# A change to a kernel

A Trainium2 kernel in Tile. Each change is traced through the code before it is run; then its result is given, and at the end why.

## The inputs

From the reference program:

~~~python
kernel_name = 'mk_gps_d2_gnn_r16_9b443a'
~~~

The reference program's inputs, by name, type and shape:

~~~text
x: float32 [625, 1024]
src: int32 [10000]
dst: int32 [10000]
L0_gnn_rms_w: float32 [1024]
L0_gnn_W_down: float32 [1024, 256]
L0_gnn_Wl: float32 [256, 256]
L0_gnn_Wr: float32 [256, 256]
L0_gnn_att: float32 [4, 64]
L0_gnn_W_up: float32 [256, 1024]
L0_mix_W_q: float32 [1024, 1024]
L0_mix_b_q: float32 [1024]
L0_mix_W_k: float32 [1024, 1024]
L0_mix_b_k: float32 [1024]
L0_mix_W_v: float32 [1024, 1024]
L0_mix_b_v: float32 [1024]
L0_mix_W_o: float32 [1024, 1024]
L0_mix_b_o: float32 [1024]
L0_ffn_w_gate: float32 [256, 1024]
L0_ffn_w_up: float32 [256, 1024]
L0_ffn_w_down: float32 [1024, 256]
L1_gnn_W_self0: float32 [1024, 1024]
L1_gnn_W_neigh0: float32 [1024, 1024]
L1_gnn_b0: float32 [1024]
L1_gnn_W_self1: float32 [1024, 1024]
L1_gnn_W_neigh1: float32 [1024, 1024]
L1_gnn_b1: float32 [1024]
L1_mix_Wq: float32 [1024, 1024]
L1_mix_bq: float32 [1024]
L1_mix_Wk: float32 [1024, 1024]
L1_mix_bk: float32 [1024]
L1_mix_Wv: float32 [1024, 1024]
L1_mix_bv: float32 [1024]
L1_mix_Wo: float32 [1024, 1024]
L1_mix_bo: float32 [1024]
L1_ffn_g1: float32 [1024]
L1_ffn_g2: float32 [1024]
L1_ffn_Wq: float32 [1024, 1024]
L1_ffn_Wkc: float32 [256, 1024]
L1_ffn_Wvc: float32 [256, 1024]
L1_ffn_Wo: float32 [1024, 1024]
L1_ffn_Wr: float32 [8, 1024]
L1_ffn_expert_bias: float32 [8]
L1_ffn_sW1: float32 [1024, 1024]
L1_ffn_sW2: float32 [1024, 1024]
L1_ffn_sW3: float32 [1024, 1024]
L1_ffn_eW1: float32 [8, 1024, 1024]
L1_ffn_eW2: float32 [8, 1024, 1024]
L1_ffn_eW3: float32 [8, 1024, 1024]
~~~

## The kernel

This version passes the check below.

~~~python
from contextlib import ExitStack
import concourse.bass as bass
import concourse.tile as tile
from concourse import mybir
from concourse.masks import make_identity
from concourse._compat import with_exitstack
FP = mybir.dt.float32
BF = mybir.dt.bfloat16
HF = mybir.dt.float16
I32 = mybir.dt.int32
AF = mybir.ActivationFunctionType
ALU = mybir.AluOpType
AX = mybir.AxisListType
PSUM = bass.MemoryType.PSUM
DRAM = bass.MemoryType.DRAM
N = 625
NT = 5
P = 125
NP = 626
HN = 313
E = 10000
ET = E // P
D = 1024
KC = D // 128
NE = 8
MAGIC = 12582912.0
FAR = -1.0e30
@with_exitstack
def gps_kernel(ctx: ExitStack, tc: tile.TileContext, w: dict, out: bass.AP):
    nc = tc.nc
    const = ctx.enter_context(tc.tile_pool(name="const", bufs=1))
    psum = ctx.enter_context(tc.tile_pool(name="psum", bufs=2, space=PSUM))
    dram = ctx.enter_context(tc.tile_pool(name="dram", bufs=1, space=DRAM))
    def ps1(name):
        return psum.tile([128, 512], FP, tag="ps1", name=name, bufs=2)
    def ps2(name):
        return psum.tile([128, 2, 512], FP, tag="ps2", name=name, bufs=3)
    x = const.tile([P, NT, D], FP, name="x")
    nc.sync.dma_start(out=x, in_=w["x"].rearrange("(t p) d -> p t d", p=P))
    ident = const.tile([128, 128], FP, name="ident")
    make_identity(nc, ident)
    eps_ln = const.tile([128, 1], FP, name="eps_ln")
    nc.vector.memset(eps_ln, 1e-5)
    eps_6 = const.tile([128, 1], FP, name="eps_6")
    nc.vector.memset(eps_6, 1e-6)
    blockmask = const.tile([128, 128], FP, name="blockmask")
    nc.vector.memset(blockmask, 0.0)
    nc.vector.memset(blockmask[0:64, 0:64], 1.0)
    nc.vector.memset(blockmask[64:128, 64:128], 1.0)
    turn = [0]
    def copy(dst, src):
        turn[0] ^= 1
        if turn[0]:
            nc.vector.tensor_copy(dst, src)
        else:
            nc.scalar.activation(dst, src, AF.Copy)
    def rows(pool, src, lo, n, tag, bufs=2):
        t = pool.tile([P, n], FP, tag=tag, name=tag, bufs=bufs)
        nc.sync.dma_start(out=t, in_=src[:, lo:lo + n].to_broadcast([P, n]))
        return t
    class Half:
        def __init__(self, pool, src, c):
            v = src.rearrange("(k p) n -> p k n", p=128)
            self.parts = []
            for i in range(2):
                t = pool.tile([128, 4, 512], FP, tag="w", name="w")
                nc.sync.dma_start(out=t, in_=v[:, 4 * i:4 * i + 4, c * 512:(c + 1) * 512])
                self.parts.append(t)
        def __call__(self, k, lo=0, n=512):
            return self.parts[k // 4][:, k % 4, lo:lo + n]
    def group(dst, pairs):
        for i, (lhsT, rhs) in enumerate(pairs):
            nc.tensor.matmul(dst, lhsT=lhsT, rhs=rhs, start=(i == 0), stop=(i == len(pairs) - 1))
    def feat(name, pairs):
        p = ps2(name)
        for h in range(2):
            group(p[:, h, :HN], [(a, b[:, h * HN:(h + 1) * HN]) for a, b in pairs])
        return p[:, :, :HN]
    def halves(ap):
        return ap.rearrange("p (h n) -> p h n", h=2)
    def nodes(t):
        return slice(t * P, (t + 1) * P)
    def pad(T):
        nc.vector.memset(T[:, :, N:NP], 0.0)
    def transpose_in(T, t, src, finish=None):
        for h in range(2):
            p = ps1("ptr").rearrange("p (c n) -> p c n", c=4)
            for c in range(4):
                k = 4 * h + c
                nc.tensor.transpose(p[:, c, :P], src[:, k * 128:(k + 1) * 128], ident[:P, :P])
            dst = T[:, 4 * h:4 * h + 4, nodes(t)]
            if finish is None:
                copy(dst, p[:, :, :P])
            else:
                finish(dst, p[:, :, :P], h)
    def norm_stats(pool):
        mv = pool.tile([P, NT, 2], FP, name="mv")
        for t in range(NT):
            st = pool.tile([P, 2, 6], FP, tag="st", name="st", bufs=2)
            for h in range(2):
                nc.vector.bn_stats(st[:, h, :], x[:, t, h * 512:(h + 1) * 512])
            nc.vector.bn_aggr(mv[:, t, :], st)
        rstd = pool.tile([P, NT], FP, name="rstd")
        nc.scalar.activation(rstd, mv[:, :, 1], AF.Sqrt, bias=eps_ln[:P], scale=1.0)
        nc.vector.reciprocal(rstd, rstd)
        return mv, rstd
    def normed(dst, t, stats):
        mv, rstd = stats
        nc.vector.tensor_scalar(dst, x[:, t, :], mv[:, t, 0:1], rstd[:, t:t + 1],
                                op0=ALU.subtract, op1=ALU.mult)
    def rms(dst, src, scratch):
        nc.scalar.activation(scratch, src, AF.Square, accum_out=dst)
        nc.scalar.activation(dst, dst, AF.Sqrt, bias=eps_6[:P], scale=1.0 / D)
        nc.vector.reciprocal(dst, dst)
    def linear_attention(pool, wpool, mid, xnT, oT, Wq, bq, Wk, bk, Wv, bv):
        bq_t = pool.tile([128, KC], FP, name="bq_t")
        nc.sync.dma_start(out=bq_t, in_=bq)
        for c in range(2):
            wk, wv = Half(wpool, Wk, c), Half(wpool, Wv, c)
            bk_t = rows(pool, bk, c * 512, 512, "bk_t")
            bv_t = rows(pool, bv, c * 512, 512, "bv_t")
            kf = mid([P, NT, 512], "kf")
            v = mid([P, NT, 4, 129], "v")
            nc.vector.memset(v[:, :, :, 128:129], 1.0)
            for t in range(NT):
                pk = ps1("pk")
                group(pk[:P], [(xnT[:, k, nodes(t)], wk(k)) for k in range(KC)])
                kb = pool.tile([P, 512], FP, tag="kb", name="kb", bufs=2)
                nc.vector.tensor_tensor(kb, pk[:P], bk_t, op=ALU.add)
                ke = pool.tile([P, 512], FP, tag="ke", name="ke", bufs=2)
                nc.scalar.activation(ke, kb, AF.Exp)
                nc.scalar.activation(kb, kb, AF.Relu)
                nc.vector.scalar_tensor_tensor(kf[:, t, :], ke, 1.0, kb, op0=ALU.min, op1=ALU.add)
                pv = ps1("pv")
                group(pv[:P], [(xnT[:, k, nodes(t)], wv(k)) for k in range(KC)])
                nc.vector.tensor_tensor(v[:, t, :, 0:128],
                                        pv[:P].rearrange("p (a b) -> p a b", a=4),
                                        bv_t.rearrange("p (a b) -> p a b", a=4), op=ALU.add)
            kv = pool.tile([128, 4, 256], FP, tag="kv", name="kv", bufs=1)
            for a in range(4):
                pkv = ps1("pkv")
                group(pkv[:, :129], [(kf[:, t, a * 128:(a + 1) * 128], v[:, t, a, :])
                                     for t in range(NT)])
                nc.vector.tensor_tensor(kv[:, a, 0:128], pkv[:, 0:128], blockmask, op=ALU.mult)
                ks = pool.tile([128, 1], FP, tag="ks", name="ks", bufs=2)
                nc.vector.tensor_copy(ks, pkv[:, 128:129])
                nc.vector.tensor_scalar(kv[:, a, 128:256], blockmask, ks, None, op0=ALU.mult)
            wq = Half(wpool, Wq, c)
            for a in range(4):
                m = 4 * c + a
                pq = feat("pq", [(wq(k, a * 128, 128), xnT[:, k, :]) for k in range(KC)])
                qe = pool.tile([128, NP], FP, tag="qe", name="qe", bufs=2)
                nc.scalar.activation(halves(qe), pq, AF.Exp, bias=bq_t[:, m:m + 1])
                qf = pool.tile([128, NP], FP, tag="qf", name="qf", bufs=2)
                nc.scalar.activation(halves(qf), pq, AF.Relu, bias=bq_t[:, m:m + 1])
                nc.vector.scalar_tensor_tensor(qf, qe, 1.0, qf, op0=ALU.min, op1=ALU.add)
                pd = feat("pd", [(kv[:, a, 128:256], qf)])
                z = pool.tile([128, NP], FP, tag="qe", name="z", bufs=2)
                nc.vector.tensor_scalar(halves(z), pd, 1e-6, None, op0=ALU.add)
                nc.vector.reciprocal(z, z)
                po = feat("po", [(kv[:, a, 0:128], qf)])
                nc.vector.tensor_tensor(halves(oT[:, m, :]), po, halves(z), op=ALU.mult)
    graph = ctx.enter_context(ExitStack())
    gpool = graph.enter_context(tc.tile_pool(name="graph", bufs=1))
    CT = gpool.tile([P, NT, NP], FP, name="CT")
    with ExitStack() as st0:
        pool = st0.enter_context(tc.tile_pool(name="l0", bufs=1))
        wpool = st0.enter_context(tc.tile_pool(name="l0w", bufs=4))
        big = st0.enter_context(tc.tile_pool(name="l0b", bufs=2))
        midp = st0.enter_context(tc.tile_pool(name="l0m", bufs=3))
        def mid(shape, name):
            return midp.tile(shape, FP, tag="mid", name=name)
        si = pool.tile([P, ET], I32, name="si")
        di = pool.tile([P, ET], I32, name="di")
        nc.scalar.dma_start(out=si, in_=w["src"])
        nc.scalar.dma_start(out=di, in_=w["dst"])
        sf = pool.tile([P, ET], FP, name="sf")
        df = pool.tile([P, ET], FP, name="df")
        nc.vector.tensor_copy(sf, si)
        nc.vector.tensor_copy(df, di)
        at = pool.tile([P, ET + NT], I32, name="at")
        nc.vector.scalar_tensor_tensor(at[:, :ET], df, float(N), sf, op0=ALU.mult, op1=ALU.add)
        ids = pool.tile([P, NT], FP, name="ids")
        nc.gpsimd.iota(ids, pattern=[[P, NT]], base=0, channel_multiplier=1,
                       allow_small_or_imprecise_dtypes=True)
        nc.vector.tensor_scalar(at[:, ET:], ids, float(N + 1), None, op0=ALU.mult)
        places = pool.tile([P, NP], HF, name="places")
        nc.gpsimd.iota(places, pattern=[[1, NP]], base=0, channel_multiplier=0,
                       allow_small_or_imprecise_dtypes=True)
        scores = dram.tile([N * N, 4], FP, name="scores")
        far = mid([P, 4 * N], "far")
        nc.gpsimd.memset(far, FAR)
        sview = scores.rearrange("(t p s) h -> t p (s h)", t=NT, p=P)
        for t in range(NT):
            nc.scalar.dma_start(out=sview[t], in_=far)
        stats = norm_stats(pool)
        xnT = big.tile([128, KC, NP], FP, tag="big", name="xnT")
        pad(xnT)
        r0 = pool.tile([P, NT], FP, name="r0")
        for t in range(NT):
            xn = midp.tile([P, 2, D], FP, tag="mid", name="xn")
            normed(xn[:, 0, :], t, stats)
            rms(r0[:, t:t + 1], xn[:, 0, :], xn[:, 1, :])
            transpose_in(xnT, t, xn[:, 0, :])
        wd = wpool.tile([128, KC, 256], FP, tag="w", name="wd")
        nc.sync.dma_start(out=wd, in_=w["W_down"].rearrange("(k p) n -> p k n", p=128))
        rw = pool.tile([128, KC], FP, name="rw")
        nc.sync.dma_start(out=rw, in_=w["rms_w"])
        nc.vector.tensor_tensor(wd, wd, rw.unsqueeze(2).to_broadcast([128, KC, 256]), op=ALU.mult)
        wlr = wpool.tile([128, 2, 512], FP, tag="w", name="wlr")
        nc.sync.dma_start(out=wlr[:, :, 0:256], in_=w["gat_Wl"].rearrange("(k p) n -> p k n", p=128))
        nc.sync.dma_start(out=wlr[:, :, 256:512], in_=w["gat_Wr"].rearrange("(k p) n -> p k n", p=128))
        att = pool.tile([P, 256], FP, name="att")
        nc.sync.dma_start(out=att, in_=w["att"].to_broadcast([P, 256]))
        xlr = mid([P, NT, 512], "xlr")
        xl1 = pool.tile([P, NT, 4, 65], FP, name="xl1")
        nc.vector.memset(xl1[:, :, :, 64:65], 1.0)
        xl_d = dram.tile([N, 256], FP, name="xl_d")
        xr_d = dram.tile([N, 256], FP, name="xr_d")
        for t in range(NT):
            pd = ps1("pxd")
            group(pd[:P, :256], [(xnT[:, k, nodes(t)], wd[:, k, :]) for k in range(KC)])
            xd = pool.tile([P, 256], FP, tag="xd", name="xd", bufs=2)
            nc.vector.tensor_scalar(xd, pd[:P, :256], r0[:, t:t + 1], None, op0=ALU.mult)
            pt = ps1("pxdT").rearrange("p (c n) -> p c n", c=4)
            for c in range(2):
                nc.tensor.transpose(pt[:, c, :P], xd[:, c * 128:(c + 1) * 128], ident[:P, :P])
            xdT = pool.tile([128, 2, P], FP, tag="xdT", name="xdT", bufs=2)
            copy(xdT, pt[:, 0:2, :P])
            pl = ps1("plr")
            group(pl[:P], [(xdT[:, k, :], wlr[:, k, :]) for k in range(2)])
            copy(xlr[:, t, :], pl[:P])
            nc.vector.tensor_copy(xl1[:, t, :, 0:64],
                                  xlr[:, t, 0:256].rearrange("p (h e) -> p h e", h=4))
        nc.scalar.dma_start(out=xl_d.rearrange("(t p) e -> p t e", p=P), in_=xlr[:, :, 0:256])
        nc.scalar.dma_start(out=xr_d.rearrange("(t p) e -> p t e", p=P), in_=xlr[:, :, 256:512])
        es = pool.tile([P, ET + NT, 4], FP, name="es")
        def score(m, lo, n):
            nc.vector.scalar_tensor_tensor(m, m, 0.2, m, op0=ALU.mult, op1=ALU.max)
            nc.vector.tensor_tensor(m, m, att.unsqueeze(1).to_broadcast([P, n, 256]), op=ALU.mult)
            nc.vector.tensor_reduce(es[:, lo:lo + n, :], m.rearrange("p t (h e) -> p t h e", h=4),
                                    AX.X, ALU.add)
            for t in range(lo, lo + n):
                nc.gpsimd.indirect_dma_start(
                    out=scores[:, :], out_offset=bass.IndirectOffsetOnAxis(ap=at[:, t:t + 1], axis=0),
                    in_=es[:, t, :], in_offset=None)
        G = 4
        for g in range(0, ET, G):
            a = pool.tile([P, G, 256], FP, tag="ga", name="ga", bufs=2)
            b = pool.tile([P, G, 256], FP, tag="gb", name="gb", bufs=2)
            for j in range(G):
                nc.gpsimd.indirect_dma_start(
                    out=a[:, j, :], out_offset=None, in_=xl_d[:, :],
                    in_offset=bass.IndirectOffsetOnAxis(ap=si[:, g + j:g + j + 1], axis=0))
                nc.gpsimd.indirect_dma_start(
                    out=b[:, j, :], out_offset=None, in_=xr_d[:, :],
                    in_offset=bass.IndirectOffsetOnAxis(ap=di[:, g + j:g + j + 1], axis=0))
            nc.vector.tensor_tensor(a, a, b, op=ALU.add)
            score(a, g, G)
        for t in range(NT):
            m = pool.tile([P, 1, 256], FP, tag="xd", name="gs", bufs=2)
            nc.vector.tensor_tensor(m[:, 0, :], xlr[:, t, 0:256], xlr[:, t, 256:512], op=ALU.add)
            score(m, ET + t, 1)
        for lo in range(0, NT, 2):
            n = min(2, NT - lo)
            pc = [ps2("pct") for _ in range(n)]
            for t in range(ET):
                od = pool.tile([P, NP], BF, tag="od", name="od", bufs=2)
                nc.vector.tensor_scalar(od, places, df[:, t:t + 1], None, op0=ALU.is_equal)
                os = pool.tile([P, 2 * P], BF, tag="os", name="os", bufs=2)
                nc.vector.tensor_scalar(os[:, :n * P], places[:, lo * P:(lo + n) * P],
                                        sf[:, t:t + 1], None, op0=ALU.is_equal)
                for j in range(n):
                    for h in range(2):
                        nc.tensor.matmul(pc[j][:P, h, :HN], lhsT=os[:, nodes(j)],
                                         rhs=od[:, h * HN:(h + 1) * HN],
                                         start=(t == 0), stop=(t == ET - 1))
            for j in range(n):
                copy(halves(CT[:, lo + j, :]), pc[j][:P, :, :HN])
        for t in range(NT):
            nc.vector.tensor_tensor(CT[:, t, nodes(t)], CT[:, t, nodes(t)], ident[:P, :P], op=ALU.add)
        oT = big.tile([128, KC, NP], FP, tag="big", name="oT")
        linear_attention(pool, wpool, mid, xnT, oT, w["L0_Wq"], w["L0_bq"], w["L0_Wk"], w["L0_bk"],
                         w["L0_Wv"], w["L0_bv"])
        goT = pool.tile([128, 2, N], FP, name="goT")
        for t in range(NT):
            sc = mid([P, N, 4], "sc")
            nc.scalar.dma_start(out=sc.rearrange("p s h -> p (s h)"), in_=sview[t])
            mx = pool.tile([P, 4], FP, tag="mx", name="mx", bufs=2)
            nc.vector.tensor_reduce(mx, sc.rearrange("p s h -> p h s"), AX.X, ALU.max)
            nc.vector.tensor_scalar(mx, mx, -1.0, None, op0=ALU.mult)
            ex = mid([P, 4, N], "ex")
            for h in range(4):
                nc.scalar.activation(ex[:, h, :], sc[:, :, h], AF.Exp, bias=mx[:, h:h + 1], scale=1.0)
            pT = mid([P, NT, 4, P], "pT")
            for s in range(NT):
                pp = ps1("pexT").rearrange("p (h n) -> p h n", h=4)
                for h in range(4):
                    nc.tensor.transpose(pp[:P, h, :P], ex[:, h, nodes(s)], ident[:P, :P])
                nc.vector.tensor_tensor(pT[:, s], pp[:P, :, :P],
                                        CT[:, s, nodes(t)].unsqueeze(1).to_broadcast([P, 4, P]),
                                        op=ALU.mult)
            pg = ps1("pg")
            pg4 = pg[:, :260].rearrange("p (h e) -> p h e", h=4)
            for h in range(4):
                group(pg4[:P, h, :], [(pT[:, s, h, :], xl1[:, s, h, :]) for s in range(NT)])
            den = pool.tile([P, 4], FP, tag="den", name="den", bufs=2)
            nc.vector.tensor_scalar(den, pg4[:P, :, 64], 1e-16, None, op0=ALU.add)
            nc.vector.reciprocal(den, den)
            go = pool.tile([P, 4, 64], FP, tag="go", name="go", bufs=2)
            nc.vector.tensor_tensor(go, pg4[:P, :, 0:64],
                                    den.unsqueeze(2).to_broadcast([P, 4, 64]), op=ALU.mult)
            pt = ps1("pgoT").rearrange("p (c n) -> p c n", c=4)
            for c in range(2):
                nc.tensor.transpose(pt[:, c, :P], go.rearrange("p h e -> p (h e)")[:, c * 128:(c + 1) * 128],
                                    ident[:P, :P])
            copy(goT[:, :, nodes(t)], pt[:, 0:2, :P])
        for c in range(2):
            bo_t = rows(pool, w["L0_bo"], c * 512, 512, "bk_t")
            wo = Half(wpool, w["L0_Wo"], c)
            wu = wpool.tile([128, 2, 512], FP, tag="w", name="wu")
            nc.sync.dma_start(out=wu, in_=w["W_up"].rearrange("(k p) n -> p k n", p=128)[:, :, c * 512:(c + 1) * 512])
            for t in range(NT):
                xc = x[:, t, c * 512:(c + 1) * 512]
                nc.gpsimd.tensor_tensor(xc, xc, bo_t, op=ALU.add)
                pp = ps1("px1")
                group(pp[:P], [(oT[:, k, nodes(t)], wo(k)) for k in range(KC)]
                      + [(goT[:, k, nodes(t)], wu[:, k, :]) for k in range(2)])
                nc.vector.tensor_tensor(xc, pp[:P], xc, op=ALU.add)
    with ExitStack() as st1:
        pool = st1.enter_context(tc.tile_pool(name="q0", bufs=1))
        wgu = pool.tile([128, KC, 512], FP, name="wgu")
        nc.sync.dma_start(out=wgu[:, :, 0:256], in_=w["w_gate"].rearrange("(k p) n -> p k n", p=128))
        nc.sync.dma_start(out=wgu[:, :, 256:512], in_=w["w_up"].rearrange("(k p) n -> p k n", p=128))
        wdn = pool.tile([128, 2, D], FP, name="wdn")
        nc.sync.dma_start(out=wdn, in_=w["w_down"].rearrange("(k p) n -> p k n", p=128))
        part = pool.tile([128, 3], FP, name="part")
        views = [wgu[:, :, 0:256], wgu[:, :, 256:512], wdn]
        for i, v in enumerate(views):
            nc.vector.tensor_reduce(part[:, i:i + 1], v, AX.XY, ALU.add, apply_absolute_value=True)
        mean1 = pool.tile([128, 128], FP, name="mean1")
        nc.vector.memset(mean1, 1.0 / (256 * D))
        pm = ps1("pm")
        group(pm[:, 0:3], [(mean1, part)])
        wmean = pool.tile([128, 3], FP, name="wmean")
        nc.vector.tensor_scalar(wmean, pm[:, 0:3], 1e-5, None, op0=ALU.max)
        wscale = pool.tile([128, 3], FP, name="wscale")
        nc.vector.reciprocal(wscale, wmean)
        for i, v in enumerate(views):
            nc.vector.tensor_scalar(v, v, wscale[:, i:i + 1], 1.0, op0=ALU.mult, op1=ALU.min)
            nc.vector.tensor_scalar(v, v, -1.0, MAGIC, op0=ALU.max, op1=ALU.add)
            nc.vector.tensor_scalar(v, v, MAGIC, None, op0=ALU.subtract)
        def quantise(dst, src, r, tag):
            nc.vector.tensor_reduce(r, src, AX.X, ALU.max, apply_absolute_value=True)
            nc.vector.tensor_scalar(r, r, 1e-5, None, op0=ALU.max)
            s = pool.tile([P, 1], FP, tag=tag, name=tag, bufs=2)
            nc.vector.reciprocal(s, r)
            nc.vector.tensor_scalar(s, s, 127.0, None, op0=ALU.mult)
            nc.vector.tensor_scalar(r, r, 1.0 / 127.0, None, op0=ALU.mult)
            nc.vector.tensor_scalar(dst, src, s, 127.0, op0=ALU.mult, op1=ALU.min)
            nc.vector.tensor_scalar(dst, dst, -128.0, MAGIC, op0=ALU.max, op1=ALU.add)
        def unmagic(dst, src, h=0):
            nc.vector.tensor_scalar(dst, src, MAGIC, None, op0=ALU.subtract)
        stats = norm_stats(pool)
        qT = pool.tile([128, KC, N], FP, name="qT")
        rx = pool.tile([P, NT], FP, name="rx")
        rh = pool.tile([P, NT], FP, name="rh")
        for t in range(NT):
            xn = pool.tile([P, D], FP, tag="xn", name="xn", bufs=2)
            normed(xn, t, stats)
            quantise(xn, xn, rx[:, t:t + 1], "sx")
            transpose_in(qT, t, xn, unmagic)
        for t in range(NT):
            pgu = ps1("pgu")
            group(pgu[:P], [(qT[:, k, nodes(t)], wgu[:, k, :]) for k in range(KC)])
            rgu = pool.tile([P, 2], FP, tag="rgu", name="rgu", bufs=2)
            nc.vector.tensor_scalar(rgu, wmean[:P, 0:2], rx[:, t:t + 1], None, op0=ALU.mult)
            sg = pool.tile([P, 256], FP, tag="sg", name="sg", bufs=2)
            nc.scalar.activation(sg, pgu[:P, 0:256], AF.Sigmoid, scale=rgu[:, 0:1])
            nc.vector.scalar_tensor_tensor(sg, pgu[:P, 0:256], rgu[:, 0:1], sg, op0=ALU.mult, op1=ALU.mult)
            nc.vector.scalar_tensor_tensor(sg, pgu[:P, 256:512], rgu[:, 1:2], sg, op0=ALU.mult, op1=ALU.mult)
            quantise(sg, sg, rh[:, t:t + 1], "sh")
            pt = ps1("phT").rearrange("p (c n) -> p c n", c=4)
            for c in range(2):
                nc.tensor.transpose(pt[:, c, :P], sg[:, c * 128:(c + 1) * 128], ident[:P, :P])
            hT = pool.tile([128, 2, P], FP, tag="hT", name="hT", bufs=2)
            unmagic(hT, pt[:, 0:2, :P])
            rd = pool.tile([P, 1], FP, tag="rd", name="rd", bufs=2)
            nc.vector.tensor_scalar(rd, wmean[:P, 2:3], rh[:, t:t + 1], None, op0=ALU.mult)
            for c in range(2):
                pp = ps1("pdn")
                group(pp[:P], [(hT[:, k, :], wdn[:, k, c * 512:(c + 1) * 512]) for k in range(2)])
                xc = x[:, t, c * 512:(c + 1) * 512]
                nc.vector.scalar_tensor_tensor(xc, pp[:P], rd, xc, op0=ALU.mult, op1=ALU.add)
    with ExitStack() as st2:
        pool = st2.enter_context(tc.tile_pool(name="l1", bufs=1))
        wpool = st2.enter_context(tc.tile_pool(name="l1w", bufs=4))
        big = st2.enter_context(tc.tile_pool(name="l1b", bufs=4))
        midp = st2.enter_context(tc.tile_pool(name="l1m", bufs=2))
        def mid(shape, name):
            return midp.tile(shape, FP, tag="mid", name=name)
        def bigT(name):
            return big.tile([128, KC, NP], FP, tag="big", name=name)
        ones = pool.tile([P, P], FP, name="ones")
        nc.vector.memset(ones, 1.0)
        for t in range(NT):
            nc.vector.tensor_tensor(CT[:, t, nodes(t)], CT[:, t, nodes(t)], ident[:P, :P], op=ALU.subtract)
        pdeg = ps2("pdeg")
        for h in range(2):
            group(pdeg[:P, h, :HN], [(ones, CT[:, s, h * HN:(h + 1) * HN]) for s in range(NT)])
        dinv = pool.tile([P, NP], FP, name="dinv")
        nc.vector.tensor_scalar(halves(dinv), pdeg[:P, :, :HN], 1.0, None, op0=ALU.max)
        nc.vector.reciprocal(dinv, dinv)
        for s in range(NT):
            nc.vector.tensor_tensor(CT[:, s, :], CT[:, s, :], dinv, op=ALU.mult)
        b0_t = pool.tile([128, KC], FP, name="b0_t")
        nc.sync.dma_start(out=b0_t, in_=w["b0"])
        stats = norm_stats(pool)
        xn = big.tile([P, NT, D], FP, tag="big", name="xn", padded_shape=[P, NT, D])
        xnT = bigT("xnT")
        pad(xnT)
        for t in range(NT):
            normed(xn[:, t, :], t, stats)
            transpose_in(xnT, t, xn[:, t, :])
        meanT = bigT("meanT")
        for k in range(KC):
            pa = feat("pa", [(xn[:, s, k * 128:(k + 1) * 128], CT[:, s, :]) for s in range(NT)])
            copy(halves(meanT[:, k, :]), pa)
        hT = bigT("hT")
        for c in range(2):
            ws, wn = Half(wpool, w["W_self0"], c), Half(wpool, w["W_neigh0"], c)
            for a in range(4):
                m = 4 * c + a
                ph = feat("ph", [(ws(k, a * 128, 128), xnT[:, k, :]) for k in range(KC)]
                          + [(wn(k, a * 128, 128), meanT[:, k, :]) for k in range(KC)])
                nc.scalar.activation(halves(hT[:, m, :]), ph, AF.Relu, bias=b0_t[:, m:m + 1])
        z = big.tile([P, NT, D], FP, tag="big", name="z")
        for c in range(2):
            wn = Half(wpool, w["W_neigh1"], c)
            for t in range(NT):
                pz = ps1("pz")
                group(pz[:P], [(hT[:, k, nodes(t)], wn(k)) for k in range(KC)])
                copy(z[:, t, c * 512:(c + 1) * 512], pz[:P])
        oT = bigT("oT")
        linear_attention(pool, wpool, mid, xnT, oT, w["L1_Wq"], w["L1_bq"], w["L1_Wk"], w["L1_bk"],
                         w["L1_Wv"], w["L1_bv"])
        for c in range(2):
            b1_t = rows(pool, w["b1"], c * 512, 512, "b1_t", bufs=1)
            bo_t = rows(pool, w["L1_bo"], c * 512, 512, "bo_t", bufs=1)
            nc.vector.tensor_tensor(b1_t, b1_t, bo_t, op=ALU.add)
            ws, wo = Half(wpool, w["W_self1"], c), Half(wpool, w["L1_Wo"], c)
            for t in range(NT):
                xc = x[:, t, c * 512:(c + 1) * 512]
                nc.gpsimd.tensor_tensor(xc, xc, b1_t, op=ALU.add)
                pp = ps1("px3")
                group(pp[:P], [(hT[:, k, nodes(t)], ws(k)) for k in range(KC)]
                      + [(oT[:, k, nodes(t)], wo(k)) for k in range(KC)]
                      + [(CT[:, s, nodes(t)], z[:, s, c * 512:(c + 1) * 512]) for s in range(NT)])
                nc.vector.tensor_tensor(xc, pp[:P], xc, op=ALU.add)
    graph.close()
    pool = ctx.enter_context(tc.tile_pool(name="moe", bufs=1))
    wpool = ctx.enter_context(tc.tile_pool(name="moew", bufs=9))
    big = ctx.enter_context(tc.tile_pool(name="moeb", bufs=3))
    def bigT(name):
        return big.tile([128, KC, NP], FP, tag="big", name=name)
    g_t = pool.tile([128, 2, KC], FP, name="g_t")
    nc.sync.dma_start(out=g_t[:, 0, :], in_=w["g1"])
    nc.sync.dma_start(out=g_t[:, 1, :], in_=w["g2"])
    eb_t = pool.tile([P, NE], FP, name="eb_t")
    nc.sync.dma_start(out=eb_t, in_=w["expert_bias"].to_broadcast([P, NE]))
    wr = pool.tile([128, KC, NE], FP, name="wr")
    nc.sync.dma_start(out=wr, in_=w["Wr"].rearrange("(k p) n -> p k n", p=128))
    def rms_T(T, X, r, which):
        pad(T)
        for t in range(NT):
            xs = pool.tile([P, D], FP, tag="xs", name="xs", bufs=2)
            rms(r[:, t:t + 1], X[:, t, :], xs)
            xs = pool.tile([P, D], FP, tag="xs", name="xs", bufs=2)
            nc.vector.tensor_scalar(xs, X[:, t, :], r[:, t:t + 1], None, op0=ALU.mult)
            def gain(dst, src, h):
                g = g_t[:, which, 4 * h:4 * h + 4].unsqueeze(2).to_broadcast([128, 4, P])
                nc.vector.tensor_tensor(dst, src, g, op=ALU.mult)
            transpose_in(T, t, xs, gain)
    stats = norm_stats(pool)
    X = big.tile([P, NT, D], FP, tag="big", name="X")
    for t in range(NT):
        normed(X[:, t, :], t, stats)
    r1 = pool.tile([P, NT], FP, name="r1")
    nxT = bigT("nxT")
    rms_T(nxT, X, r1, 0)
    kcT = pool.tile([128, 2, NP], FP, name="kcT")
    vc = pool.tile([P, NT, 256], FP, name="vc")
    wkc = wpool.tile([128, KC, 256], FP, tag="w", name="wkc")
    nc.sync.dma_start(out=wkc, in_=w["Wkc"].rearrange("(k p) n -> p k n", p=128))
    wvc = wpool.tile([128, KC, 256], FP, tag="w", name="wvc")
    nc.sync.dma_start(out=wvc, in_=w["Wvc"].rearrange("(k p) n -> p k n", p=128))
    for a in range(2):
        pk = feat("pkc", [(wkc[:, k, a * 128:(a + 1) * 128], nxT[:, k, :]) for k in range(KC)])
        copy(halves(kcT[:, a, :]), pk)
    for t in range(NT):
        pv = ps1("pvc")
        group(pv[:P, :256], [(nxT[:, k, nodes(t)], wvc[:, k, :]) for k in range(KC)])
        copy(vc[:, t, :], pv[:P, :256])
    aT = bigT("aT")
    for c in range(2):
        wq = Half(wpool, w["Wq"], c)
        for hh in range(2):
            head = 2 * c + hh
            qT = pool.tile([128, 2, NP], FP, tag="qT", name="qT", bufs=2)
            for a in range(2):
                pq = feat("pq", [(wq(k, (2 * hh + a) * 128, 128), nxT[:, k, :]) for k in range(KC)])
                copy(halves(qT[:, a, :]), pq)
            pT = pool.tile([P, NT, NP], FP, tag="pT", name="pT", bufs=1)
            pad(pT)
            for t in range(NT):
                psc = ps2("psc").rearrange("p h n -> p (h n)")
                for lo, hi in ((0, 512), (512, N)):
                    group(psc[:P, lo:hi], [(qT[:, a, nodes(t)], kcT[:, a, lo:hi]) for a in range(2)])
                mx = pool.tile([P, 1], FP, tag="mx", name="mx", bufs=2)
                nc.vector.tensor_reduce(mx, psc[:P, :N], AX.X, ALU.max)
                nc.vector.tensor_scalar(mx, mx, -1.0 / 16.0, None, op0=ALU.mult)
                pr = pool.tile([P, N], FP, tag="pr", name="pr", bufs=2)
                den = pool.tile([P, 1], FP, tag="den", name="den", bufs=2)
                nc.scalar.activation(pr, psc[:P, :N], AF.Exp, bias=mx, scale=1.0 / 16.0, accum_out=den)
                nc.vector.reciprocal(den, den)
                nc.vector.tensor_scalar(pr, pr, den, None, op0=ALU.mult)
                pp = ps2("ppT").rearrange("p h (c n) -> p (h c) n", c=4)
                for s in range(NT):
                    nc.tensor.transpose(pp[:P, s, :P], pr[:, nodes(s)], ident[:P, :P])
                copy(pT[:, :, nodes(t)], pp[:P, 0:NT, :P])
            for a in range(2):
                po = feat("po", [(vc[:, s, a * 128:(a + 1) * 128], pT[:, s, :]) for s in range(NT)])
                copy(halves(aT[:, 2 * head + a, :]), po)
    for c in range(2):
        wo = Half(wpool, w["Wo"], c)
        for t in range(NT):
            pp = ps1("pX2")
            group(pp[:P], [(aT[:, k, nodes(t)], wo(k)) for k in range(KC)])
            xc = X[:, t, c * 512:(c + 1) * 512]
            nc.vector.tensor_tensor(xc, pp[:P], xc, op=ALU.add)
    r2 = pool.tile([P, NT], FP, name="r2")
    tT = bigT("tT")
    rms_T(tT, X, r2, 1)
    nc.gpsimd.tensor_tensor(x, x, X, op=ALU.add)
    lg = pool.tile([P, NT, NE], FP, name="lg")
    for t in range(NT):
        pl = ps1("plg")
        group(pl[:P, :NE], [(tT[:, k, nodes(t)], wr[:, k, :]) for k in range(KC)])
        nc.vector.tensor_tensor(lg[:, t, :], pl[:P, :NE], eb_t, op=ALU.add)
    def wide(v):
        return v.unsqueeze(2).to_broadcast([P, NT, NE])
    def small(name):
        return pool.tile([P, NT], FP, name=name)
    m0 = small("m0")
    nc.vector.tensor_reduce(m0, lg, AX.X, ALU.max)
    nc.vector.tensor_tensor(lg, lg, wide(m0), op=ALU.subtract)
    nc.scalar.activation(lg, lg, AF.Exp)
    nc.vector.tensor_reduce(m0, lg, AX.X, ALU.add)
    nc.vector.reciprocal(m0, m0)
    nc.vector.tensor_tensor(lg, lg, wide(m0), op=ALU.mult)
    num = pool.tile([P, NT, NE], FP, name="num")
    nc.gpsimd.iota(num, pattern=[[0, NT], [1, NE]], base=-99, channel_multiplier=0,
                   allow_small_or_imprecise_dtypes=True)
    best, hots = [], []
    for i in range(2):
        m = small(f"best{i}")
        nc.vector.tensor_reduce(m, lg, AX.X, ALU.max)
        hot = pool.tile([P, NT, NE], FP, name=f"hot{i}")
        nc.vector.tensor_tensor(hot, lg, wide(m), op=ALU.is_equal)
        nc.vector.tensor_tensor(hot, hot, num, op=ALU.mult)
        first = small(f"first{i}")
        nc.vector.tensor_reduce(first, hot, AX.X, ALU.min)
        nc.vector.tensor_tensor(hot, num, wide(first), op=ALU.is_equal)
        if i == 0:
            nc.vector.scalar_tensor_tensor(lg, hot, -2.0, lg, op0=ALU.mult, op1=ALU.add)
        best.append(m)
        hots.append(hot)
    e2, p1 = small("e2"), small("p1")
    nc.vector.tensor_tensor(e2, best[1], best[0], op=ALU.subtract)
    nc.scalar.activation(e2, e2, AF.Exp)
    nc.vector.tensor_scalar(p1, e2, 1.0, None, op0=ALU.add)
    nc.vector.reciprocal(p1, p1)
    nc.vector.tensor_tensor(e2, e2, p1, op=ALU.mult)
    comb = pool.tile([P, NT, NE], FP, name="comb")
    nc.vector.tensor_tensor(comb, hots[0], wide(p1), op=ALU.mult)
    nc.vector.tensor_tensor(hots[1], hots[1], wide(e2), op=ALU.mult)
    nc.vector.tensor_tensor(comb, comb, hots[1], op=ALU.add)
    for e in range(-1, NE):
        W1, W3, W2 = (w["s" + k] if e < 0 else w["e" + k][e] for k in ("W1", "W3", "W2"))
        hT = bigT("hT")
        for c in range(2):
            w1, w3 = Half(wpool, W1, c), Half(wpool, W3, c)
            for a in range(4):
                p1_ = feat("p1", [(w1(k, a * 128, 128), tT[:, k, :]) for k in range(KC)])
                p3_ = feat("p3", [(w3(k, a * 128, 128), tT[:, k, :]) for k in range(KC)])
                sg = pool.tile([128, 2, HN], FP, tag="sg", name="sg", bufs=2)
                nc.scalar.activation(sg, p1_, AF.Sigmoid)
                nc.vector.tensor_tensor(sg, p1_, sg, op=ALU.mult)
                nc.vector.tensor_tensor(halves(hT[:, 4 * c + a, :]), p3_, sg, op=ALU.mult)
        for c in range(2):
            w2 = Half(wpool, W2, c)
            for t in range(NT):
                pp = ps1("py")
                group(pp[:P], [(hT[:, k, nodes(t)], w2(k)) for k in range(KC)])
                xc = x[:, t, c * 512:(c + 1) * 512]
                if e < 0:
                    nc.vector.tensor_tensor(xc, pp[:P], xc, op=ALU.add)
                else:
                    nc.vector.scalar_tensor_tensor(xc, pp[:P], comb[:, t, e:e + 1], xc,
                                                   op0=ALU.mult, op1=ALU.add)
                if e == NE - 1:
                    nc.sync.dma_start(out=out[nodes(t), c * 512:(c + 1) * 512], in_=xc)
def _layout(i):
    import numpy as np
    def T(a):
        return np.swapaxes(a, -1, -2)
    def row(a):
        return a.reshape(1, -1)
    def col(a):
        return a.reshape(-1, 128).T
    return {
        "x": i["x"],
        "src": i["src"].reshape(P, ET),
        "dst": i["dst"].reshape(P, ET),
        "rms_w": col(i["L0_gnn_rms_w"]),
        "W_down": i["L0_gnn_W_down"],
        "gat_Wl": i["L0_gnn_Wl"],
        "gat_Wr": i["L0_gnn_Wr"],
        "att": row(i["L0_gnn_att"]),
        "W_up": i["L0_gnn_W_up"],
        "L0_Wq": i["L0_mix_W_q"],
        "L0_bq": col(i["L0_mix_b_q"]),
        "L0_Wk": i["L0_mix_W_k"],
        "L0_bk": row(i["L0_mix_b_k"]),
        "L0_Wv": i["L0_mix_W_v"],
        "L0_bv": row(i["L0_mix_b_v"]),
        "L0_Wo": i["L0_mix_W_o"],
        "L0_bo": row(i["L0_mix_b_o"]),
        "w_gate": T(i["L0_ffn_w_gate"]),
        "w_up": T(i["L0_ffn_w_up"]),
        "w_down": T(i["L0_ffn_w_down"]),
        "W_self0": i["L1_gnn_W_self0"],
        "W_neigh0": i["L1_gnn_W_neigh0"],
        "b0": col(i["L1_gnn_b0"]),
        "W_self1": i["L1_gnn_W_self1"],
        "W_neigh1": i["L1_gnn_W_neigh1"],
        "b1": row(i["L1_gnn_b1"]),
        "L1_Wq": T(i["L1_mix_Wq"]),
        "L1_bq": col(i["L1_mix_bq"]),
        "L1_Wk": T(i["L1_mix_Wk"]),
        "L1_bk": row(i["L1_mix_bk"]),
        "L1_Wv": T(i["L1_mix_Wv"]),
        "L1_bv": row(i["L1_mix_bv"]),
        "L1_Wo": T(i["L1_mix_Wo"]),
        "L1_bo": row(i["L1_mix_bo"]),
        "g1": col(i["L1_ffn_g1"]),
        "g2": col(i["L1_ffn_g2"]),
        "Wq": T(i["L1_ffn_Wq"]),
        "Wkc": T(i["L1_ffn_Wkc"]),
        "Wvc": T(i["L1_ffn_Wvc"]),
        "Wo": T(i["L1_ffn_Wo"]),
        "Wr": T(i["L1_ffn_Wr"]),
        "expert_bias": row(i["L1_ffn_expert_bias"]),
        "sW1": T(i["L1_ffn_sW1"]),
        "sW2": T(i["L1_ffn_sW2"]),
        "sW3": T(i["L1_ffn_sW3"]),
        "eW1": T(i["L1_ffn_eW1"]),
        "eW2": T(i["L1_ffn_eW2"]),
        "eW3": T(i["L1_ffn_eW3"]),
    }
def kernel(**inputs):
    import numpy as np
    import concourse.bacc as bacc
    from concourse.bass_utils import run_bass_kernel_spmd as run
    nc = bacc.Bacc("TRN2", target_bir_lowering=False, num_devices=1)
    arrays, args = {}, {}
    for name, a in _layout({k: np.asarray(v) for k, v in inputs.items()}).items():
        a = np.ascontiguousarray(a)
        arrays[f"in_{name}_dram"] = a
        args[name] = nc.dram_tensor(f"in_{name}_dram", a.shape, mybir.dt.from_np(a.dtype),
                                    kind="ExternalInput").ap()
    out = nc.dram_tensor("out_0_dram", (N, D), FP, kind="ExternalOutput").ap()
    with tile.TileContext(nc) as tc:
        gps_kernel(tc, args, out)
    r = run(nc, [arrays], core_ids=[0])
    return r.results[0]["out_0_dram"]
~~~

## The check

Each version is built for the chip and then run in the instruction-level simulator with its race detector on. The run must end, and the outputs must be finite and agree with the reference within bounds. A version can fail by a data race, a semaphore race, a deadlock, NaN or inf, wrong values, a read of memory that it has not written, or a refusal by the build. The simulator fills memory that was never written with NaN and refuses most reads of bytes that still belong to an earlier tile. Tile gives a tile its slot at its first write; tiles of one tag take their slots in the order in which the code first writes them, while other ready work may be reordered; a deadlock over slots is found when the kernel is built.

## Change 1, to the kernel above

~~~diff
--- before.py
+++ after.py
@@ -23,6 +23,8 @@
 D = 1024
 KC = D // 128
 NE = 8
+NB = 17
+NB_MIN = 10
 MAGIC = 12582912.0
 FAR = -1.0e30
 @with_exitstack
@@ -458,29 +460,33 @@
                       + [(CT[:, s, nodes(t)], z[:, s, c * 512:(c + 1) * 512]) for s in range(NT)])
                 nc.vector.tensor_tensor(xc, pp[:P], xc, op=ALU.add)
     graph.close()
-    pool = ctx.enter_context(tc.tile_pool(name="moe", bufs=1))
-    wpool = ctx.enter_context(tc.tile_pool(name="moew", bufs=9))
-    big = ctx.enter_context(tc.tile_pool(name="moeb", bufs=3))
+    wpool = ctx.enter_context(tc.tile_pool(name="moew", bufs=7))
+    keep = ctx.enter_context(tc.tile_pool(name="moek", bufs=1))
+    tT = keep.tile([128, KC, NP], FP, name="tT")
+    rows_d = dram.tile([N + 1, D], FP, name="rows_d")
+    slots_d = dram.tile([128 * NB, 1], I32, name="slots_d")
+    y_d = dram.tile([128 * NB, D], FP, name="y_d")
+    g_t = keep.tile([128, 2, KC], FP, name="g_t")
+    nc.sync.dma_start(out=g_t[:, 0, :], in_=w["g1"])
+    nc.sync.dma_start(out=g_t[:, 1, :], in_=w["g2"])
+    def by_gain(dst, src, which, h, n):
+        g = g_t[:, which, 4 * h:4 * h + 4].unsqueeze(2).to_broadcast([128, 4, n])
+        nc.vector.tensor_tensor(dst, src, g, op=ALU.mult)
+    attn = ctx.enter_context(ExitStack())
+    pool = attn.enter_context(tc.tile_pool(name="moe", bufs=1))
+    big = attn.enter_context(tc.tile_pool(name="moeb", bufs=3))
     def bigT(name):
         return big.tile([128, KC, NP], FP, tag="big", name=name)
-    g_t = pool.tile([128, 2, KC], FP, name="g_t")
-    nc.sync.dma_start(out=g_t[:, 0, :], in_=w["g1"])
-    nc.sync.dma_start(out=g_t[:, 1, :], in_=w["g2"])
-    eb_t = pool.tile([P, NE], FP, name="eb_t")
-    nc.sync.dma_start(out=eb_t, in_=w["expert_bias"].to_broadcast([P, NE]))
-    wr = pool.tile([128, KC, NE], FP, name="wr")
-    nc.sync.dma_start(out=wr, in_=w["Wr"].rearrange("(k p) n -> p k n", p=128))
-    def rms_T(T, X, r, which):
+    def rms_T(T, X, r, which, store=None):
         pad(T)
         for t in range(NT):
             xs = pool.tile([P, D], FP, tag="xs", name="xs", bufs=2)
             rms(r[:, t:t + 1], X[:, t, :], xs)
             xs = pool.tile([P, D], FP, tag="xs", name="xs", bufs=2)
             nc.vector.tensor_scalar(xs, X[:, t, :], r[:, t:t + 1], None, op0=ALU.mult)
-            def gain(dst, src, h):
-                g = g_t[:, which, 4 * h:4 * h + 4].unsqueeze(2).to_broadcast([128, 4, P])
-                nc.vector.tensor_tensor(dst, src, g, op=ALU.mult)
-            transpose_in(T, t, xs, gain)
+            if store is not None:
+                nc.scalar.dma_start(out=store[nodes(t), :], in_=xs)
+            transpose_in(T, t, xs, lambda dst, src, h: by_gain(dst, src, which, h, P))
     stats = norm_stats(pool)
     X = big.tile([P, NT, D], FP, tag="big", name="X")
     for t in range(NT):
@@ -539,9 +545,20 @@
             xc = X[:, t, c * 512:(c + 1) * 512]
             nc.vector.tensor_tensor(xc, pp[:P], xc, op=ALU.add)
     r2 = pool.tile([P, NT], FP, name="r2")
-    tT = bigT("tT")
-    rms_T(tT, X, r2, 1)
+    zero = pool.tile([128, D], FP, name="zero")
+    nc.gpsimd.memset(zero, 0.0)
+    nc.scalar.dma_start(out=rows_d[N:N + 1, :], in_=zero[0:1, :])
+    for b in range(NB_MIN, NB):
+        nc.scalar.dma_start(out=y_d[b * 128:(b + 1) * 128, :], in_=zero)
+    rms_T(tT, X, r2, 1, rows_d)
     nc.gpsimd.tensor_tensor(x, x, X, op=ALU.add)
+    attn.close()
+    pool = ctx.enter_context(tc.tile_pool(name="exp", bufs=1))
+    wpool2 = ctx.enter_context(tc.tile_pool(name="moew2", bufs=4))
+    eb_t = pool.tile([P, NE], FP, name="eb_t")
+    nc.sync.dma_start(out=eb_t, in_=w["expert_bias"].to_broadcast([P, NE]))
+    wr = pool.tile([128, KC, NE], FP, name="wr")
+    nc.sync.dma_start(out=wr, in_=w["Wr"].rearrange("(k p) n -> p k n", p=128))
     lg = pool.tile([P, NT, NE], FP, name="lg")
     for t in range(NT):
         pl = ps1("plg")
@@ -581,35 +598,144 @@
     nc.vector.tensor_scalar(p1, e2, 1.0, None, op0=ALU.add)
     nc.vector.reciprocal(p1, p1)
     nc.vector.tensor_tensor(e2, e2, p1, op=ALU.mult)
-    comb = pool.tile([P, NT, NE], FP, name="comb")
-    nc.vector.tensor_tensor(comb, hots[0], wide(p1), op=ALU.mult)
-    nc.vector.tensor_tensor(hots[1], hots[1], wide(e2), op=ALU.mult)
-    nc.vector.tensor_tensor(comb, comb, hots[1], op=ALU.add)
-    for e in range(-1, NE):
-        W1, W3, W2 = (w["s" + k] if e < 0 else w["e" + k][e] for k in ("W1", "W3", "W2"))
-        hT = bigT("hT")
+    before = pool.tile([P, P], FP, name="before")
+    nc.gpsimd.memset(before, 1.0)
+    nc.gpsimd.affine_select(out=before, in_=before, pattern=[[1, P]], compare_op=ALU.is_gt, fill=0.0,
+                            base=0, channel_multiplier=-1)
+    ones = pool.tile([P, P], FP, name="ones")
+    nc.vector.memset(ones, 1.0)
+    both = pool.tile([P, NT, NE], FP, name="both")
+    nc.vector.tensor_tensor(both, hots[0], hots[1], op=ALU.add)
+    prank = ps1("prank")
+    flat = both.rearrange("p t e -> p (t e)")
+    group(prank[:P, 0:NT * NE], [(before, flat)])
+    rank = pool.tile([P, NT + 1, NE], FP, name="rank")
+    nc.vector.tensor_copy(rank[:, 0:NT, :], prank[:P, 0:NT * NE].rearrange("p (t e) -> p t e", t=NT))
+    ptot = ps1("ptot")
+    group(ptot[:P, 0:NT * NE], [(ones, flat)])
+    upto = pool.tile([P, NT + 1, NE], FP, name="upto")
+    nc.vector.memset(upto[:, 0, :], 0.0)
+    for t in range(NT):
+        nc.vector.tensor_tensor(upto[:, t + 1, :], upto[:, t, :], ptot[:P, t * NE:(t + 1) * NE], op=ALU.add)
+    nblk = pool.tile([P, NE], I32, name="nblk")
+    nc.vector.tensor_scalar(nblk, upto[:, NT, :], 127.0, None, op0=ALU.add)
+    nc.vector.tensor_scalar(nblk, nblk, 7, None, op0=ALU.arith_shift_right)
+    ends = [pool.tile([P, NE], FP, name=f"ends{i}") for i in range(4)]
+    nc.vector.tensor_copy(ends[0], nblk)
+    first_blk = pool.tile([P, NE], FP, name="first_blk")
+    for i in range(3):
+        d = 1 << i
+        nc.vector.tensor_copy(ends[i + 1][:, 0:d], ends[i][:, 0:d])
+        nc.vector.tensor_tensor(ends[i + 1][:, d:NE], ends[i][:, d:NE], ends[i][:, 0:NE - d], op=ALU.add)
+    nc.vector.tensor_tensor(first_blk, ends[3], ends[0], op=ALU.subtract)
+    nc.vector.tensor_scalar(first_blk, first_blk, 128.0, None, op0=ALU.mult)
+    rank = rank[:, 0:NT, :]
+    nc.vector.tensor_tensor(rank, rank, upto[:, 0:NT, :], op=ALU.add)
+    nc.vector.tensor_tensor(rank, rank, first_blk.unsqueeze(1).to_broadcast([P, NT, NE]), op=ALU.add)
+    place_f = pool.tile([P, 2, NT], FP, name="place_f")
+    for i in range(2):
+        nc.vector.tensor_tensor(hots[i], hots[i], rank, op=ALU.mult)
+        nc.vector.tensor_reduce(place_f[:, i, :], hots[i], AX.X, ALU.add)
+    place = pool.tile([P, 2, NT], I32, name="place")
+    nc.vector.tensor_copy(place, place_f)
+    at_b = pool.tile([P, 2, NT], I32, name="at_b")
+    nc.vector.tensor_scalar(at_b, place, 7, None, op0=ALU.arith_shift_right)
+    at_p = pool.tile([P, 2, NT], I32, name="at_p")
+    nc.vector.tensor_scalar(at_p, place, 127, None, op0=ALU.bitwise_and)
+    at_s = pool.tile([P, 2, NT], I32, name="at_s")
+    nc.vector.scalar_tensor_tensor(at_s, at_p, float(NB), at_b, op0=ALU.mult, op1=ALU.add)
+    token = pool.tile([P, NT], I32, name="token")
+    nc.gpsimd.iota(token, pattern=[[P, NT]], base=0, channel_multiplier=1)
+    none = pool.tile([128, NB], I32, name="none")
+    nc.gpsimd.memset(none, N)
+    slots_v = slots_d.rearrange("(p b) o -> p (b o)", b=NB)
+    nc.scalar.dma_start(out=slots_v, in_=none)
+    for i in range(2):
+        for t in range(NT):
+            nc.gpsimd.indirect_dma_start(
+                out=slots_d[:, :], out_offset=bass.IndirectOffsetOnAxis(ap=at_s[:, i, t:t + 1], axis=0),
+                in_=token[:, t:t + 1], in_offset=None)
+    slots = pool.tile([128, NB], I32, name="slots")
+    nc.scalar.dma_start(out=slots, in_=slots_v)
+    blk = pool.tile([P, NB, NE], FP, name="blk")
+    nc.gpsimd.iota(blk, pattern=[[1, NB], [0, NE]], base=0, channel_multiplier=0,
+                   allow_small_or_imprecise_dtypes=True)
+    nc.vector.tensor_tensor(blk, blk, ends[3].unsqueeze(1).to_broadcast([P, NB, NE]), op=ALU.is_ge)
+    exp_f = pool.tile([P, NB], FP, name="exp_f")
+    nc.vector.tensor_reduce(exp_f, blk, AX.X, ALU.add)
+    meta = pool.tile([P, NB + 1], I32, name="meta")
+    nc.vector.tensor_scalar(meta[:, 0:NB], exp_f, float(NE - 1), None, op0=ALU.min)
+    nc.vector.tensor_copy(meta[:, NB:NB + 1], ends[3][:, NE - 1:NE])
+    count = nc.values_load(meta[0:1, NB:NB + 1], min_val=0, max_val=NB,
+                           skip_runtime_bounds_check_because="a sum of eight clamped counts of blocks")
+    hT = pool.tile([128, KC, NP], FP, name="hT")
+    for c in range(2):
+        w1, w3 = Half(wpool, w["sW1"], c), Half(wpool, w["sW3"], c)
+        for a in range(4):
+            p1_ = feat("p1", [(w1(k, a * 128, 128), tT[:, k, :]) for k in range(KC)])
+            p3_ = feat("p3", [(w3(k, a * 128, 128), tT[:, k, :]) for k in range(KC)])
+            sg = pool.tile([128, 2, HN], FP, tag="sg", name="sg", bufs=2)
+            nc.scalar.activation(sg, p1_, AF.Sigmoid)
+            nc.vector.tensor_tensor(sg, p1_, sg, op=ALU.mult)
+            nc.vector.tensor_tensor(halves(hT[:, 4 * c + a, :]), p3_, sg, op=ALU.mult)
+    def block(b):
+        e = nc.values_load(meta[0:1, b:b + 1], engines=(mybir.EngineType.SP,), min_val=0, max_val=NE - 1,
+                           skip_runtime_bounds_check_because="clamped to the experts' range on the chip")
+        W1, W3, W2 = (w["e" + k][bass.ds(e, 1)].rearrange("o a b -> (o a) b") for k in ("W1", "W3", "W2"))
+        xg = pool.tile([128, D], FP, tag="xg", name="xg", bufs=3)
+        nc.gpsimd.indirect_dma_start(out=xg, out_offset=None, in_=rows_d[:, :],
+                                     in_offset=bass.IndirectOffsetOnAxis(ap=slots[:, b:b + 1], axis=0))
+        xgT = pool.tile([128, KC, 128], FP, tag="xgT", name="xgT", bufs=2)
+        for h in range(2):
+            p = ps1("pxg").rearrange("p (c n) -> p c n", c=4)
+            for c in range(4):
+                k = 4 * h + c
+                nc.tensor.transpose(p[:, c, :], xg[:, k * 128:(k + 1) * 128], ident)
+            by_gain(xgT[:, 4 * h:4 * h + 4, :], p, 1, h, 128)
+        hb = pool.tile([128, KC, 128], FP, tag="hb", name="hb", bufs=2)
         for c in range(2):
             w1, w3 = Half(wpool, W1, c), Half(wpool, W3, c)
+            pu = ps2("pu")
+            group(pu[:, 0, :], [(xgT[:, k, :], w1(k)) for k in range(KC)])
+            group(pu[:, 1, :], [(xgT[:, k, :], w3(k)) for k in range(KC)])
+            su = pool.tile([128, 512], FP, tag="su", name="su", bufs=2)
+            nc.scalar.activation(su, pu[:, 0, :], AF.Sigmoid)
+            nc.vector.tensor_tensor(su, pu[:, 0, :], su, op=ALU.mult)
+            nc.vector.tensor_tensor(su, pu[:, 1, :], su, op=ALU.mult)
+            p = ps1("phb").rearrange("p (c n) -> p c n", c=4)
             for a in range(4):
-                p1_ = feat("p1", [(w1(k, a * 128, 128), tT[:, k, :]) for k in range(KC)])
-                p3_ = feat("p3", [(w3(k, a * 128, 128), tT[:, k, :]) for k in range(KC)])
-                sg = pool.tile([128, 2, HN], FP, tag="sg", name="sg", bufs=2)
-                nc.scalar.activation(sg, p1_, AF.Sigmoid)
-                nc.vector.tensor_tensor(sg, p1_, sg, op=ALU.mult)
-                nc.vector.tensor_tensor(halves(hT[:, 4 * c + a, :]), p3_, sg, op=ALU.mult)
+                nc.tensor.transpose(p[:, a, :], su[:, a * 128:(a + 1) * 128], ident)
+            copy(hb[:, 4 * c:4 * c + 4, :], p)
+        yb = pool.tile([128, D], FP, tag="yb", name="yb", bufs=2)
+        py = ps2("pyb")
         for c in range(2):
-            w2 = Half(wpool, W2, c)
-            for t in range(NT):
-                pp = ps1("py")
-                group(pp[:P], [(hT[:, k, nodes(t)], w2(k)) for k in range(KC)])
-                xc = x[:, t, c * 512:(c + 1) * 512]
-                if e < 0:
-                    nc.vector.tensor_tensor(xc, pp[:P], xc, op=ALU.add)
-                else:
-                    nc.vector.scalar_tensor_tensor(xc, pp[:P], comb[:, t, e:e + 1], xc,
-                                                   op0=ALU.mult, op1=ALU.add)
-                if e == NE - 1:
-                    nc.sync.dma_start(out=out[nodes(t), c * 512:(c + 1) * 512], in_=xc)
+            w2 = Half(wpool2, W2, c)
+            group(py[:, c, :], [(hb[:, k, :], w2(k)) for k in range(KC)])
+            copy(yb[:, c * 512:(c + 1) * 512], py[:, c, :])
+        nc.scalar.dma_start(out=y_d[b * 128:(b + 1) * 128, :], in_=yb)
+    for b in range(NB_MIN):
+        block(b)
+    def rest(b):
+        with tc.If(count > b):
+            block(b)
+            if b + 1 < NB:
+                rest(b + 1)
+    rest(NB_MIN)
+    w2s = [Half(wpool2, w["sW2"], c) for c in range(2)]
+    for t in range(NT):
+        for i, weight in enumerate((p1, e2)):
+            yg = pool.tile([P, D], FP, tag="xg", name="yg", bufs=3)
+            nc.gpsimd.indirect_dma_start(out=yg, out_offset=None, in_=y_d[:, :],
+                                         in_offset=bass.IndirectOffsetOnAxis(ap=place[:, i, t:t + 1], axis=0))
+            nc.vector.scalar_tensor_tensor(x[:, t, :], yg, weight[:, t:t + 1], x[:, t, :],
+                                           op0=ALU.mult, op1=ALU.add)
+    for t in range(NT):
+        for c in range(2):
+            pp = ps1("py")
+            group(pp[:P], [(hT[:, k, nodes(t)], w2s[c](k)) for k in range(KC)])
+            xc = x[:, t, c * 512:(c + 1) * 512]
+            nc.vector.tensor_tensor(xc, pp[:P], xc, op=ALU.add)
+        nc.sync.dma_start(out=out[nodes(t), :], in_=x[:, t, :])
 def _layout(i):
     import numpy as np
     def T(a):
~~~

### Trace

1. Hunks in order.
 - Constants NB=17 and NB_MIN=10.
 - `moew` goes from 9 to 7 slots. A new pool `moek` holds tT and g_t. New DRAM tiles are rows_d [626,1024], slots_d [2176,1] and y_d [2176,1024]. `moe`/`moeb` move under the stack `attn`. rms_T gains a store.
 - Zero row and zero blocks are written, then `attn.close()`, then pools `exp` and `moew2`.
 - The dense expert loop is replaced by ranking, scatter, a block loop with nested `tc.If`, and gathers.

2. Space in the attention phase, which is close, in bytes per partition padded to 32.
 - const: 20480+512+32+32+512 = 21568.
 - moew: 7×8192 = 57344, giving 78912. moek: 20032+64, giving 99008.
 - moe: mv 64, st 128, rstd 32, xs 8192, r1 32, kcT 5024, vc 5120, qT 10048, pT 12544, mx 64, pr 5056, den 64, r2 32, zero 4096, together 50496, giving 149504.
 - moeb: 3×20480 = 61440, giving 210944.
 - The Trainium skill's SBUF page puts usable space at about 208 KiB, so about 1,900 bytes remain. The former layout came to 209568.

3. Space in the expert phase: 99008 + moew2 32768 + exp. The large exp tiles are hT 20032, sg 5056, xg 12288, xgT 8192, hb 8192, su 4096 and yb 8192 = 66048, with under 5 KiB of small ones. The total is near 202 KB, so it fits. PSUM tags are untouched: 2×2 KiB + 3×4 KiB = 16 KiB.

4. moeb has three slots. Which tiles use it? X, nxT and aT only; tT is now in `keep`. Nothing waits for a fourth slot. In moew a block takes eight tiles over seven slots: the eighth write (second part of w3, c=1) needs the first w1 part of c=0 released. That part's last reader is the c=0 matmul group, which needs only earlier tiles, so no cycle forms.

5. Rank. `pattern=[[1, P]]` with `channel_multiplier=-1` and is_gt keeps before[p,j]=1 for j>p. As lhsT, the output at j is the sum over p<j, an exclusive rank. At j=0 it is 0, and at j=124 it counts 124 rows. upto[:,0]=0, upto[:,1]=tile 0's total, and upto[:,5] holds each expert's count. All are small whole numbers in fp32.

6. Blocks. nblk=(count+127)>>7: count 0 gives 0, 128 gives 1, 129 gives 2. The scan over d=1,2,4 gives inclusive ends for eight experts; each step writes a different tile, so there is no overlap hazard. first_blk=(ends3−ends0)×128. The total is at least ceil(1250/128)=10 and at most floor((1250+8×127)/128)=floor(2266/128)=17, matching both constants.

7. Is the integer work legal? The shift and `bitwise_and` run on VectorE with int32 source and destination in SBUF and integer immediates. The vector pages say bit operations pass raw bits, so 7 and 127 act as integers. at_s=(place&127)×17+(place>>7) stays at or below 2175, below 2^24, hence exact through fp32. GpSimd gets memset, iota and affine_select on SBUF only, never PSUM.

8. Does the layout of slots agree? slots_d is viewed `(p b)` with b=17, so index p·17+b lands at slots[p,b]. Place 0 maps to [0,0], place 129 to [1,1], place 2175 to [127,16]. Block b writes y_d rows b·128+p, which equals place, so `ap=place[:, i, t:t + 1]` reads the right row. A token's two destinations differ because hots[1] excludes the first choice via `-2.0` added into lg.

9. Order through DRAM: `none` to slots_d, then ten scatters, then the read. The DMA page warns that queue order does not order writes, so completion waits are needed. All are accesses to one dram-pool tile, and each scatter declares `slots_d[:, :]`, so Tile orders each pair. rows_d: the stores of xs and row 625 precede gathers declaring `rows_d[:, :]`.

10. Unwritten bytes? Padding slots hold 625, and row 625 comes from `zero[0:1, :]`. rows_d rows 0..624 come from five stores of 125. y_d rows 1280..2175 are zeroed by b=10..16, and rows 0..1279 are written by ten unconditional blocks. slots is filled on all 128×17. meta is written in columns 0..16 and 17. upto and rank are filled before use; rank's sixth row is never read.

11. Expert of a block: blk = (b>=ends[e]), summed. With ends 2,3,..., b=0 gives 0, b=2 gives 1. Unused blocks give 8, clamped to 7. The register e is loaded on SP, and Half issues on nc.sync, the same engine. `[bass.ds(e, 1)]` gives [1,1024,1024], and merging a size-1 dimension is a plain view.

12. Block arithmetic: xg holds rows without gain, and by_gain with which=1 applies g2 after transpose, with shapes [128,4,128] against a broadcast n=128. pu[:,0] and pu[:,1] are separate 2 KiB banks, each one full group of 512 columns. VectorE gets one PSUM input per instruction (`pu[:, 0, :], su`). hb takes chunks 4c..4c+3 and w2 contracts over k=0..7, consistent with Half's row order.

13. Conditional part: could `rest` skip a needed block? count=13 runs 10, 11, 12 and stops at `count > 13`. Nested bodies contain whole blocks, with tiles born and last used inside. y_d writes inside are followed by gathers outside on the same tile; Tile owns those waits. The builder's handling of values_load and its keyword is not printed, which leaves some risk.

14. Tail: w2s takes four tiles from four moew2 slots after all blocks are done, and all four stay live for the last loop, which needs no fifth. x gains p1·y + e2·y, then the shared expert, the same sum in another order. The out store per t follows both c halves. Reuse of the `xg` tag by yg has three slots and ordered readers.

15. Weighing: no definite fault was met. The riskiest accesses are the runtime-selected expert weights and the y_d gather after conditionals; the latter is closed by the zeroing loop `for b in range(NB_MIN, NB)` and by Tile's tracking of y_d. Residual doubt lies in the margin of about 1,900 bytes and the nested If. The forecast is that this version passes.

Verdict before the run: it passes the check (chance of passing: 77 in 100).

### Result

The version passed the check. It also gave the right result on a Trainium2 chip.

## Why change 1 passed

A near version deadlocked:

~~~text
DeadlockException: Deadlock detected!
Tile w_8953 (needed by I-8859, BassTileConditionalBlock from kernel.py::718) is waiting for a slot of tag 'w' (without tag= or offset=, a tile's tag is its name) of pool 'moew2' (bufs=4); all of that tag's slots are held by w_8851, w_8853, w_8855, w_8857.
If the tiles on a line above must be live at the same time, raise bufs= for their tag or give some of them another tag.
  line 807, in kernel: with tile.TileContext(nc) as tc:
~~~

From that version to this one:

~~~diff
--- before.py
+++ after.py
@@ -546,7 +546,9 @@
             nc.vector.tensor_tensor(xc, pp[:P], xc, op=ALU.add)
     r2 = pool.tile([P, NT], FP, name="r2")
-    zero = pool.tile([1, D], FP, name="zero")
-    nc.vector.memset(zero, 0.0)
-    nc.scalar.dma_start(out=rows_d[N:N + 1, :], in_=zero)
+    zero = pool.tile([128, D], FP, name="zero")
+    nc.gpsimd.memset(zero, 0.0)
+    nc.scalar.dma_start(out=rows_d[N:N + 1, :], in_=zero[0:1, :])
+    for b in range(NB_MIN, NB):
+        nc.scalar.dma_start(out=y_d[b * 128:(b + 1) * 128, :], in_=zero)
     rms_T(tT, X, r2, 1, rows_d)
     nc.gpsimd.tensor_tensor(x, x, X, op=ALU.add)
@@ -714,5 +716,4 @@
     for b in range(NB_MIN):
         block(b)
-    w2s = [Half(wpool2, w["sW2"], c) for c in range(2)]
     def rest(b):
         with tc.If(count > b):
@@ -721,4 +722,5 @@
                 rest(b + 1)
     rest(NB_MIN)
+    w2s = [Half(wpool2, w["sW2"], c) for c in range(2)]
     for t in range(NT):
         for i, weight in enumerate((p1, e2)):
~~~

The easiest place to break is the order of first writes in `moew2`, tag "w", `bufs=4`. Each `Half` takes two tiles, so `w2s = [Half(wpool2, w["sW2"], c) for c in range(2)]` takes all four slots, and holds them until the last `group(pp[:P], ...)` of the final loop.

In this version that line follows `rest(NB_MIN)`. Every `w2 = Half(wpool2, W2, c)` inside the blocks has had its slot and its last reader before w2s asks for one.

In the near version w2s stood before `def rest(b)`. The message shows the effect: four tiles, w_8851, w_8853, w_8855 and w_8857, hold every slot, and w_8953, needed by the `BassTileConditionalBlock`, waits. The four are the w2s tiles: their numbers step by two and end just before I-8859, the conditional, as four tiles and their loads written right before it would, while a block puts matmuls between its two pairs. Their last readers, the final loop's matmuls, write `ps1` tiles over two slots, which are freed by the accumulation into x; that follows the gathers of y_d, which the conditional blocks write. So the release waits for the conditional, and the conditional for the release. The slot rule comes from the message and the code.

The other difference, zeroing `y_d` rows for `range(NB_MIN, NB)`, covers blocks skipped at run time. What its absence would do is not run, since the near version never built.

The trace in hindsight. The forecast was right. The deciding step is 14: w2s takes four of four moew2 slots "after all blocks are done", with no fifth tile needed. It states the order but does not test what the opposite order would do; step 15 ranks y_d and the nested If instead, so the real risk is closed only briefly.

Step 4 holds for every block: once a block's first seven moew tiles are written they fill all seven slots, so its eighth, the second part of w3 for c=1, waits for one of those seven, of which the first w1 part of c=0 is read out first. That reader needs only earlier tiles, so the no-cycle conclusion stands.

Step 2's 210944 and margin of about 1,900 bytes recount correctly. The result settles the doubts over space, values_load and the nested If.

To carry over. When a change adds tiles that stay live past a Tile conditional in the same pool and tag as tiles written inside it, count the slots held at the conditional's start and check that no holder's release depends on work after it.
